# A change to a kernel

A Trainium2 kernel in raw Bass. Each change is traced through the code before it is run; then its result is given, and at the end why.

## The inputs

From the reference program:

~~~python
kernel_name = 'mk_adaln_ffn_d1_seqx_r4_ae4c08'
~~~

The reference program's inputs, by name, type and shape:

~~~text
x: float32 [2, 1024, 256]
itok_BxS_0_999: int32 [2, 1024]
itok_BxS_0_4: int32 [2, 1024]
cond_512: float32 [2, 128]
cond_64: float32 [2, 64]
fside_Bx32_0: float32 [2, 32]
mask_BxS_ik0: int32 [2, 1024]
L0_cond_pw_g: float32 [250, 256]
L0_cond_pw_b: float32 [250, 256]
L0_cond_cp_g: float32 [5, 256]
L0_cond_cp_b: float32 [5, 256]
L0_cond_tm_g: float32 [5, 256]
L0_cond_tm_b: float32 [5, 256]
L0_cond_ms_g: float32 [3, 256]
L0_cond_ms_b: float32 [3, 256]
L0_cond_mem_W1: float32 [128, 256]
L0_cond_mem_b1: float32 [256]
L0_cond_mem_W2: float32 [256, 256]
L0_cond_mem_b2: float32 [256]
L0_cond_mem_g: float32 [256]
L0_cond_mem_be: float32 [256]
L0_cond_noi_W1: float32 [64, 256]
L0_cond_noi_b1: float32 [256]
L0_cond_noi_W2: float32 [256, 256]
L0_cond_noi_b2: float32 [256]
L0_cond_noi_g: float32 [256]
L0_cond_noi_be: float32 [256]
L0_cond_res_W1: float32 [32, 256]
L0_cond_res_b1: float32 [256]
L0_cond_res_W2: float32 [256, 256]
L0_cond_res_b2: float32 [256]
L0_cond_res_g: float32 [256]
L0_cond_res_be: float32 [256]
L0_cond_int_W1: float32 [1536, 256]
L0_cond_int_b1: float32 [256]
L0_cond_int_W2: float32 [256, 256]
L0_cond_int_b2: float32 [256]
L0_cond_int_g: float32 [256]
L0_cond_int_be: float32 [256]
L0_cond_aw: float32 [6]
L0_ffn_Wg: float32 [8, 256]
L0_ffn_W1: float32 [8, 512, 256]
L0_ffn_b1: float32 [8, 512]
L0_ffn_A1: float32 [8, 16, 256]
L0_ffn_B1: float32 [8, 512, 16]
L0_ffn_W2: float32 [8, 256, 512]
L0_ffn_b2: float32 [8, 256]
L0_ffn_A2: float32 [8, 16, 512]
L0_ffn_B2: float32 [8, 256, 16]
L0_ffn_W3: float32 [8, 512, 256]
L0_ffn_b3: float32 [8, 512]
L0_ffn_A3: float32 [8, 16, 256]
L0_ffn_B3: float32 [8, 512, 16]
~~~

## The kernel

This version passes the check below. Parts that the changes do not touch are left out, as marked.

~~~python
from collections import namedtuple
from contextlib import ExitStack
import numpy as np
import concourse.bass as bass
from concourse import mybir
F32 = mybir.dt.float32
F16 = mybir.dt.float16
BF16 = mybir.dt.bfloat16
I32 = mybir.dt.int32
U32 = mybir.dt.uint32
ALU = mybir.AluOpType
ACT = mybir.ActivationFunctionType
AX_X = mybir.AxisListType.X
P = 128
T, D, H, E, R, K = 2048, 256, 512, 8, 16, 2
DC, HC = D // P, H // P
TILES = T // P
KB = 2
BT = KB * P
NB = T // BT
NBATCH = 2
SLOT_TILES = (T * K) // P + E - 1
PAD = P
# ... lines 24 to 31 stand in the diff
NKIND = 3
ROWS = 96
NET_S, NET_B1 = 0, NKIND * NBATCH
NET_INT, NET_W1 = NET_B1 + 3 * DC, NET_B1 + 4 * DC
NET_W2 = NET_W1 + 3 * D
NET = NET_W2 + 3 * DC * D
ds = bass.ds
def build(nc, a, out):
    with ExitStack() as ctx:
        def sb(name, shape, dt):
            return ctx.enter_context(nc.sbuf_tensor(name, shape, dt))
        def psum(name, shape, dt=F32):
# ... lines 44 to 51 stand in the diff
        ident16 = sb("ident16", [P, P], F16)
        ones16 = sb("ones16", [P, P], F16)
        before = sb("before", [P, P], F16)
        before8 = sb("before8", [P, E, E], F32)
        iota_p = sb("iota_p", [P, P], F16)
        iota_e = sb("iota_e", [P, E], F32)
        iota_s = sb("iota_s", [P, SLOT_TILES], F32)
        token1 = sb("token1", [P, K, TILES], F32)
        pad_row = sb("pad_row", [P, 1], F32)
        top = sb("top", [P, TILES * 8], F32)
# ... lines 62 to 78 left out
        bias_blk = part(NB * DC)
# ... lines 80 to 90 left out
        u_split = part(KB * D, F16).rearrange("p (k n) -> p k n", k=KB)
# ... lines 92 to 95 left out
        lora_k = part(LORA // 2, F16)
# ... lines 97 to 114 left out
        lo5 = w_lo[:, 3 * WE + 2 * LORA:6 * WE].bitcast(F32)
        hi5 = w_hi[:, 3 * WE + 2 * LORA:6 * WE].bitcast(F32)
# ... lines 117 to 132 left out
        mlp_h = net_small[:, 0:12].rearrange("p (k c b) -> p k c b", k=3, c=DC)
# ... lines 134 to 140 left out
        lora_f = w_lo[:, 3 * WE:3 * WE + 2 * LORA].bitcast(F32)
        lora_h = w_hi[:, 3 * WE:3 * WE + LORA]
        lora_l = w_hi[:, 3 * WE + LORA:3 * WE + 2 * LORA]
        at[0] = 0
        biases = part(E * BE)
        rows_in = [part(D, F16) for _ in range(2)]
        rowsT = [part(D, F16) for _ in range(2)]
        h1_sb = [part(H) for _ in range(2)]
        h3_sb = [part(H) for _ in range(2)]
        silu_sb = [part(H) for _ in range(2)]
        g_sb = [part(H) for _ in range(2)]
        gT_hi = [part(H // 2, F16) for _ in range(2)]
        gT_lo = [part(H // 2, F16) for _ in range(2)]
# ... lines 154 to 162 left out
        picked = part((TILES + 1) * E // 2, F16).rearrange("p (j e) -> p j e", e=E)
# ... lines 164 to 182 left out
        gate_h = part(K * TILES // 2, F16).rearrange("p (k j) -> p k j", k=K)
        in_tile = part(NC_ * SLOT_TILES).rearrange("p (n s) -> p n s", n=NC_)
        col_hot = part(NC_ * P // 2, F16).rearrange("p (n c) -> p n c", n=NC_)
        tile_val = part(NC_ * 3 * SLOT_TILES // 2, F16).rearrange("p (n v s) -> p n v s", n=NC_, v=3)
# ... lines 187 to 193 left out
        ps_rowsT = [bank[4][:, 0:256].bitcast(F16), bank[5][:, 0:256].bitcast(F16)]
        ps_gT, ps_y = bank[6], bank[7]
        block = ctx.enter_context(nc.Block())
        def after(engine, semaphore, count):
            if not isinstance(count, int) or count > 0:
                engine.wait_ge(semaphore, count)
        def before_plain(engine, semaphore, count):
            engine.wait_ge(semaphore, count)
            if not isinstance(count, int):
                engine.sem_inc(S.passed, 1)
        def experts_of(engine, i):
            if isinstance(i, int):
                first, n = max(i - 2, 0), min(i + 2, SLOT_TILES) - max(i - 2, 0)
            else:
                first, n = i - 2, 4
            _, e = nc.values_load_multi_w_load_instructions(tile_expert[0:1, ds(first, n)], engines=(engine,),
# ... lines 210 to 212 left out
            missing = 2 - i if isinstance(i, int) and i < 2 else 0
            return [None] * missing + list(e) + [None] * 4
        @block.sync
        def _(sp):
            x_v = a.x.rearrange("(j p) d -> p j d", p=P)
            xt_v = x_tok.rearrange("p (j d) -> p j d", d=D)
            sp.dma_start(path_ids, a.path_ids).then_inc(S.ids_in, 16)
            sp.dma_start(xt_v[:, 0:2 * KB, :], x_v[:, 0:2 * KB, :]).then_inc(S.x_first, 16)
            sp.dma_start(ids_i[0:ROWS, :], a.onehot_ids).then_inc(S.onehot_ids_in, 16)
            w1_v = a.int_W1.rearrange("(c p) n -> p c n", p=P)
# ... lines 223 to 228 stand in the diff
            sp.dma_start(xT[:, :, 0:2 * BT], xT_v[:, :, 0:2 * BT]).then_inc(S.xT_first, 16)
            def load_weights(e, parts):
                for p in parts:
# ... lines 232 to 269 stand in the diff
            sp.wait_ge(S.u_lo, NB)
            sp.wait_ge(S.w_lo, E * HALVES)
            sp.wait_ge(S.u_out, 16 * NB)
            sp.dma_start(biases, a.biases.partition_broadcast(P)).then_inc(S.biases_in, 16)
            sp.wait_ge(S.added0, 16 * ((SLOT_TILES + 1) // 2))
            sp.wait_ge(S.added1, 16 * (SLOT_TILES // 2))
        @block.gpsimd
        def _(pool):
            eq, gt = ALU.not_equal, ALU.is_gt
# ... lines 279 to 291 left out
            def gather_path(b):
                if not isinstance(b, int) or b:
                    pool.wait_ge(S.h_pre, b)
                n = b + 1
                pool.tensor_copy(path_now, path_ids[:, ds(b * KB, KB)]).then_inc(S.path_now, 1)
                before_plain(pool, S.path_now, n)
                for k in range(KB):
                    pool.indirect_dma_start(pw_rows[:, k, :], None, a.path_tab,
                                            bass.IndirectOffsetOnAxis(ap=path_now[:, k:k + 1], axis=0)
                                            ).then_inc(S.path_in, 16)
# ... lines 302 to 306 left out
            def rstd_x(b):
                rstd(x_mv[:, :, 1], x_ve, x_rs, S.x_mv, (b + 1) * KB, S.x_ve, S.x_rstd, b + 1)
            def rstd_h(b):
                rstd(h_mv[:, :, 1], h_ve, h_rs, S.h_mv, (b + 1) * KB, S.h_ve, S.h_rstd, b + 1)
            def rstd_c(b):
                rstd(c_mv[:, :, 1], c_ve, c_rs, S.c_mv, (b + 1) * KB, S.c_ve, S.c_rstd, b + 1)
            def low_part(e, h):
                n = e * HALVES + h
                pool.wait_ge(S.w_hi, n + 1)
                pool.tensor_tensor(w_lo[:, ds(e * WE + h * HALF, HALF)], w_full[h % 3],
                                   w_hi[:, ds(e * WE + h * HALF, HALF)], ALU.subtract).then_inc(S.w_lo, 1)
            def scale_u(b):
                pool.wait_ge(S.chat, (b + 1) * KB)
                after(pool, S.uT_ps, b)
                after(pool, S.u_lo, b)
# ... lines 322 to 326 left out
            pool.wait_ge(S.ids_in, 16)
            gather_path(0)
            pool.iota(iota_p[:, :], [[1, P]], base=0, channel_multiplier=0,
                      allow_small_or_imprecise_dtypes=True).then_inc(S.const, 1)
            pool.iota(iota_e[:, :], [[1, E]], base=0, channel_multiplier=0,
                      allow_small_or_imprecise_dtypes=True).then_inc(S.const, 1)
            pool.iota(iota_s[:, :], [[1, SLOT_TILES]], base=0, channel_multiplier=0,
                      allow_small_or_imprecise_dtypes=True).then_inc(S.const, 1)
            pool.iota(token1[:, :, :], [[0, K], [P, TILES]], base=1, channel_multiplier=1,
                      allow_small_or_imprecise_dtypes=True).then_inc(S.const, 1)
            pool.iota(pad_row[:, :], [[0, 1]], base=T + 1, channel_multiplier=1,
                      allow_small_or_imprecise_dtypes=True).then_inc(S.const, 1)
            pool.memset(ones16[:, :], 1.0).then_inc(S.const, 1)
# ... lines 340 to 372 stand in the diff
                after(pool, (S.rowsT_ps0, S.rowsT_ps1)[v], h)
                n = i + 1
                pool.tensor_copy(gather_now[v], slot_rows[:, ds(i, 1), 0]).then_inc(S.gather_now, 1)
                before_plain(pool, S.gather_now, n)
                pool.indirect_dma_start(rows_in[v], None, u_rows,
                                        bass.IndirectOffsetOnAxis(ap=gather_now[v], axis=0)
                                        ).then_inc((S.rows0, S.rows1)[v], 16)
            def add_rows(i, h, v):
                after(pool, (S.added1, S.added0)[v], 16 * (h + v))
                n = i + 1
                pool.tensor_copy(scatter_now[v], slot_rows[:, ds(i, 1), 1]).then_inc(S.scatter_now, 1)
                pool.wait_ge(S.scatter_now, n)
                before_plain(pool, S.y_gated, n)
                pool.indirect_dma_start(out, bass.IndirectOffsetOnAxis(ap=scatter_now[v], axis=0),
                                        y_gated[v], None, compute_op=ALU.add
                                        ).then_inc((S.added0, S.added1)[v], 16)
            pool.wait_ge(S.u_out, 16 * NB)
            pool.wait_ge(S.slot_rows, 2)
            pool.wait_ge(S.out_in, 32)
# ... lines 392 to 398 left out
            with pool.Fori(1, turns) as m:
# ... lines 400 to 403 left out
                add_rows(i, i // 2, i % 2)
                if i + ahead < SLOT_TILES:
                    gather_rows(i + ahead, (i + ahead) // 2, (i + ahead) % 2)
        @block.scalar
        def _(act):
            act.dma_start(aw_sb, a.aw.partition_broadcast(P)).then_inc(S.aw_in, 16)
            act.dma_start(gain_f, a.gains).then_inc(S.gain_in, 16)
            act.dma_start(shift_Z, a.shiftZ.rearrange("(c p) k r -> p c k r", p=P)).then_inc(S.shift_in, 16)
            act.dma_start(lora_f, a.lora).then_inc(S.lora_in, 16)
# ... lines 413 to 424 stand in the diff
                    act.activation(mlp_h[:, k, c, :], ps_lora[:, (k * DC + c) * 2:(k * DC + c) * 2 + 2], ACT.Silu,
                                   bias=mlp_b1[:, k, c:c + 1]).then_inc(S.mlp_h, 1)
            def high_part(e, h):
                n = e * HALVES + h
                act.wait_ge(S.w_sum, n + 1)
                act.copy(w_hi[:, ds(e * WE + h * HALF, HALF)], w_full[h % 3]).then_inc(S.w_hi, 1)
            def copy_T(b):
                act.wait_ge(S.xT_ps, b + 1)
                after(act, S.prod_s, b)
                act.copy(xhT, ps_xT[:, :]).then_inc(S.xhT, 1)
                act.wait_ge(S.hT_ps, b + 1)
                after(act, S.prod_h, b)
                act.copy(hhT, ps_hT[:, :]).then_inc(S.hhT, 1)
            def hidden(b):
                act.wait_ge(S.l1_ps, b + 1)
                after(act, S.l2_ps, b)
                for c in range(DC):
                    act.activation(zT[:, c, :], ps_l1[:, c * BT:(c + 1) * BT], ACT.Silu,
                                   bias=bias_blk[:, ds(b * DC + c, 1)]).then_inc(S.zT, 1)
            def u_high(b):
                act.wait_ge(S.u, b + 1)
                after(act, S.u_out, 16 * b)
                act.copy(u_split[:, :, 0:D], u).then_inc(S.u_hi, 1)
            def copy_uT(b):
                act.wait_ge(S.uT_ps, b + 1)
                after(act, S.lg_ps, b)
                act.copy(uT_sb, ps_u[:, :]).then_inc(S.uT, 1)
# ... lines 452 to 468 stand in the diff
            block_of(1)
            with act.Fori(2, NB - 1) as b:
                block_of(b)
            block_of(NB - 1, last=True)
            u_high(NB - 1)
            copy_uT(NB - 1)
            act.wait_ge(S.gap, 1)
            act.activation(e2, gap, ACT.Exp).then_inc(S.e2, 1)
            def copy_rowsT(i, v):
                act.wait_ge((S.rowsT_ps0, S.rowsT_ps1)[v], i[1] + 1)
                after(act, S.h3_ps, i[0] - 1)
                act.copy(rowsT[v], ps_rowsT[v]).then_inc(S.rowsT, 1)
# ... lines 481 to 483 left out
            def gT_high(i, v):
                act.wait_ge(S.gT_ps, i[0] + 1)
                after(act, S.y_ps, i[0] - 1)
                act.copy(gT_hi[v], ps_gT[:, :]).then_inc(S.gT_hi, 1)
            def gated(i, v):
                act.wait_ge(S.y, i[0] + 1)
                after(act, (S.added0, S.added1)[v], 16 * i[1])
                act.activation(y_gated[v], y_sb[v], ACT.Copy, scale=slot_gate[:, ds(i[0], 1)]).then_inc(S.y_gated, 1)
# ... lines 492 to 506 left out
            with act.Fori(2, 2 + turns) as m:
# ... lines 508 to 512 left out
        def _(dve):
            mul, add, sub = ALU.mult, ALU.add, ALU.subtract
            def norm_x(b):
                n = (b + 1) * KB
                for k in range(KB):
                    dve.bn_stats(x_st[:, 6 * k:6 * k + 6], x_tok[:, ds((b * KB + k) * D, D)]).then_inc(S.x_st, 1)
                before_plain(dve, S.x_st, n)
                for k in range(KB):
                    dve.bn_aggr(x_mv[:, k, :], x_st[:, 6 * k:6 * k + 6]).then_inc(S.x_mv, 1)
            def norm_h(b):
                n = (b + 1) * KB
                dve.wait_ge(S.x_rstd, b + 1)
                after(dve, S.xT_ps, b)
                for k in range(KB):
                    dve.tensor_scalar(xh[:, k, :], x_tok[:, ds((b * KB + k) * D, D)], x_mv[:, k, 0:1],
                                      x_rs[:, k:k + 1], sub, mul).then_inc(S.xhat, 1)
                dve.wait_ge(S.xhat, (b + 1) * KB)
                dve.wait_ge(S.path_in, (b + 1) * KB * 16)
                after(dve, S.hT_ps, b)
                dve.tensor_tensor(hh, xh, pw_rows[:, :, 0:D], mul).then_inc(S.h_scaled, 1)
                dve.wait_ge(S.h_scaled, b + 1)
                dve.tensor_tensor(hh, hh, pw_rows[:, :, D:], add).then_inc(S.h_pre, 1)
                dve.wait_ge(S.h_pre, b + 1)
                for k in range(KB):
                    dve.bn_stats(h_st[:, 6 * k:6 * k + 6], hh[:, k, :]).then_inc(S.h_st, 1)
                before_plain(dve, S.h_st, n)
                for k in range(KB):
                    dve.bn_aggr(h_mv[:, k, :], h_st[:, 6 * k:6 * k + 6]).then_inc(S.h_mv, 1)
            def finish_h(b):
                dve.wait_ge(S.h_rstd, b + 1)
                for k in range(KB):
                    dve.tensor_scalar(hh[:, k, :], hh[:, k, :], h_mv[:, k, 0:1], h_rs[:, k:k + 1],
                                      sub, mul).then_inc(S.hhat, 1)
            def products_x(b):
                dve.wait_ge(S.xhT, b + 1)
                dve.wait_ge(S.gt_ps, b + 1)
                after(dve, S.l1_ps, b)
# ... lines 550 to 552 left out
            def products_h(b):
                dve.wait_ge(S.hhT, b + 1)
                dve.wait_ge(S.gh_ps, b + 1)
                dve.tensor_tensor(prod_h, hhT, ps_g0[:, :], mul).then_inc(S.prod_h, 1)
            def second_layer(b):
                n = (b + 1) * KB
                dve.wait_ge(S.l2_ps, b + 1)
                after(dve, S.u_scaled, b)
# ... lines 561 to 568 left out
            def norm_c(b):
                dve.wait_ge(S.c_rstd, b + 1)
                for k in range(KB):
                    dve.tensor_scalar(c_sb[:, k, :], c_sb[:, k, :], c_mv[:, k, 0:1], c_rs[:, k:k + 1],
                                      sub, mul).then_inc(S.chat, 1)
# ... lines 574 to 576 left out
            def top_two(b):
                n = (b + 1) * KB
                dve.wait_ge(S.lg_ps, b + 1)
                after(dve, S.top_e, b * 2)
# ... lines 581 to 589 left out
                dve.tensor_copy(top[:, ds(b * KB * 8, KB * 8)], top_now).then_inc(S.top_e, 1)
                dve.tensor_copy(top_e[:, ds(b * KB * 8, KB * 8)], top_e_now).then_inc(S.top_e, 1)
            def merge(e, h):
                n = e * HALVES + h
                dve.wait_ge(S.lora_ps, n + 1)
                dve.wait_ge((S.w1s_in, S.w3s_in, S.w2s_in)[h // 2], (e + 1) * 16)
                after(dve, S.w_lo, n - 2)
                dve.scalar_tensor_tensor(w_full[h % 3], w_stage[h // 2][:, (h % 2) * HALF:(h % 2 + 1) * HALF],
                                         WSCALE, ps_lora[:, :], mul, add).then_inc(S.w_sum, 1)
# ... lines 599 to 608 left out
            dve.wait_ge(S.aw_in, 16)
            dve.tensor_reduce(aw_m, aw_sb, AX_X, ALU.max, negate=True).then_inc(S.aw_max, 1)
            dve.wait_ge(S.x_first, 16)
            norm_x(0)
# ... lines 613 to 622 left out
            dve.wait_ge(S.mixw, 2)
            dve.wait_ge(S.gain_in, 16)
            for k, w in enumerate((0, 1, 5)):
                dve.tensor_scalar(gain_f[:, k, :], gain_f[:, k, :], mixw[0:ROWS, w:w + 1], None, mul).then_inc(S.gain_s, 1)
            dve.wait_ge(S.shift_in, 16)
            for k, w in enumerate((0, 1, 5)):
                dve.tensor_scalar(shift_Z[:, :, k, :], shift_Z[:, :, k, :], mixw[:, w:w + 1], None, mul).then_inc(S.shift_z, 1)
            norm_h(0)
            dve.wait_ge(S.onehot_ids_in, 16)
# ... lines 632 to 637 stand in the diff
            split_table(slice(NKIND, NKIND + 1), 1)
            dve.wait_ge(S.w1x_in, 16)
            dve.tensor_scalar(wx, int_w1[:, 4:6, :], mixw[:, 2:3], None, mul).then_inc(S.wx, 1)
            for n in (3, 4):
                dve.wait_ge(S.wx, n - 2)
# ... lines 643 to 648 stand in the diff
                dve.wait_ge(S.net_rows_in, 16)
                dve.tensor_tensor(v[:, 0:2, :], ps_u[0:NBATCH, :].rearrange("p (k n) -> p k n", k=2),
                                  mlp_b2[0:NBATCH, 0:2, :], add).then_inc(S.v, 1)
                dve.tensor_tensor(v[:, 2, :], ps_l2[0:NBATCH, 0:D], mlp_b2[0:NBATCH, 2, :], add).then_inc(S.v, 1)
                dve.wait_ge(S.v, 2)
                for k in range(3):
                    dve.bn_stats(mlp_st[0:NBATCH, k, :], v[:, k, :]).then_inc(S.v_st, 1)
                dve.wait_ge(S.v_st, 3)
                for k in range(3):
                    dve.bn_aggr(mlp_mv[0:NBATCH, k, :], mlp_st[0:NBATCH, k, :]).then_inc(S.v_mv, 1)
            def networks_norm():
# ... lines 660 to 667 left out
                dve.wait_ge(S.v, 7)
                for k in range(3):
                    dve.tensor_scalar(v[:, k, :], v[:, k, :], mixw[0:NBATCH, 2 + k:3 + k], None, mul).then_inc(S.v, 1)
                dve.wait_ge(S.vT_ps, 1)
                dve.tensor_copy(mlp_vT, ps_l2[:, D:D + 12].rearrange("p (k b) -> p k b", b=NBATCH)).then_inc(S.vT, 1)
                dve.wait_ge(S.bias_ps, 1)
                for bat in range(NBATCH):
                    for c in range(DC):
                        n = NB // NBATCH
# ... lines 677 to 718 stand in the diff
            top_two(NB - 1)
            dve.wait_ge(S.const, 10)
            top3 = top[:, :].rearrange("p (j n) -> p j n", n=8)
            tope3 = top_e[:, :].rearrange("p (j n) -> p j n", n=8)
            dve.wait_ge(S.top_e, 2 * NB)
            dve.wait_ge(S.w_lo, E * HALVES)
            dve.wait_ge(S.u_out, 16 * NB)
            ie = iota_e[:, :].unsqueeze(1).to_broadcast([P, TILES, E])
            for k in range(K):
# ... lines 728 to 774 left out
            for n, val in enumerate((token1[:, :, :], gate_h, gate_f)):
# ... lines 776 to 794 left out
            inv = 1.0 / WSCALE
            def h1_of(i, v, at):
                dve.wait_ge(S.h1_ps, i + 1)
                after(dve, S.silu, i - 1)
                dve.scalar_tensor_tensor(h1_sb[v], ps_h1[v][:, :], inv, biases[:, ds(at, H)], mul, add).then_inc(S.h1, 1)
            def g_of(i, v, at):
                dve.wait_ge(S.h3_ps, i + 1)
                dve.scalar_tensor_tensor(h3_sb[v], ps_h3[v][:, :], inv, biases[:, ds(at + H, H)], mul, add).then_inc(S.h3, 1)
                dve.wait_ge(S.h3, i + 1)
                dve.wait_ge(S.silu, i + 1)
                after(dve, S.gT_ps, i - 1)
# ... lines 806 to 809 left out
            def y_of(i, v, at):
                dve.wait_ge(S.y_ps, i + 1)
                after(dve, S.y_gated, i - 1)
                dve.scalar_tensor_tensor(y_sb[v], ps_y[:, 0:D], inv, biases[:, ds(at + 2 * H, D)], mul, add).then_inc(S.y, 1)
# ... lines 814 to 832 left out
            with dve.Fori(2, 2 + turns) as m:
# ... lines 834 to 837 left out
        def _(pe):
            def transpose_T(b):
                for src, ready, freed, dst, done in ((xh, S.xhat, S.xhT, ps_xT, S.xT_ps),
                                                     (hh, S.hhat, S.hhT, ps_hT, S.hT_ps)):
                    pe.wait_ge(ready, (b + 1) * KB)
                    after(pe, freed, b)
                    for k in range(KB):
                        for c in range(DC):
                            last = pe.transpose(dst[:, c * BT + k * P:c * BT + (k + 1) * P],
                                                src[:, k, c * P:(c + 1) * P], ident[:, :])
                    last.then_inc(done, 1)
            def gains(b, kind, dst, freed, n, done):
                after(pe, freed, n)
                for c in range(DC):
                    last = pe.matmul(dst[:, c * BT:(c + 1) * BT], gain_tab[:, kind, c * P:(c + 1) * P],
                                     onehot[:, ds(b * BT, BT)], start=True, stop=True)
# ... lines 854 to 869 stand in the diff
            def layer1(b, c, between):
                hid = slice(c * P, (c + 1) * P)
                o = ps_l1[:, c * BT:(c + 1) * BT]
                if c == 0:
                    after(pe, S.zT, b * DC)
                for n in range(DC):
                    pe.matmul(o, wx[:, n, hid], xT[:, n, ds(b * BT, BT)], start=(n == 0), stop=False)
                pe.matmul(o, gain_tab[:, 3, hid], onehot[:, ds(b * BT, BT)], start=False, stop=False)
                for prod, ready, w in ((prod_t, S.prod_t, 2), (prod_s, S.prod_s, 10), (prod_h, S.prod_h, 0)):
                    if c == 0:
                        pe.wait_ge(ready, b + 1)
                    for n in range(DC):
                        last = pe.matmul(o, int_w1[:, w + n, hid], prod[:, n * BT:(n + 1) * BT],
                                         start=False, stop=(w == 0 and n == DC - 1))
                    if w == 2:
                        between()
                if c == DC - 1:
                    last.then_inc(S.l1_ps, 1)
            def layer2(b):
                pe.wait_ge(S.zT, (b + 1) * DC)
                after(pe, S.c, b)
# ... lines 891 to 895 left out
            def transpose_u(b):
                pe.wait_ge(S.u, b + 1)
                after(pe, S.lg, b)
# ... lines 899 to 909 left out
            def gains_ts(b):
                gains(b, 1, ps_g0, S.prod_h, b, S.gt_ps)
                gains(b, 2, ps_g1, S.prod_s, b, S.gs_ps)
            def gains_h(b):
                gains(b, 0, ps_g0, S.prod_t, b + 1, S.gh_ps)
            pe.wait_ge(S.w1_in, 32)
            pe.wait_ge(S.shift_z, 3)
            for n, (k, c) in enumerate((k, c) for k in range(NKIND) for c in range(DC)):
# ... lines 918 to 920 left out
            pe.wait_ge(S.net_in, 16)
            for k, n in enumerate((128, 64, 32)):
                for c in range(DC):
                    last = pe.matmul(ps_lora[:, (k * DC + c) * 2:(k * DC + c) * 2 + 2], mlp_w1[0:n, k, c * P:(c + 1) * P],
                                     mlp_s[0:n, k, :], start=True, stop=True)
            last.then_inc(S.mlp_h_ps, 1)
            pe.wait_ge(S.gain_s, 4)
            pe.wait_ge(S.const, 1)
            transpose_T(0)
            pe.wait_ge(S.tab, 10)
            pe.wait_ge(S.onehot, 1)
            gains_ts(0)
            gains_h(0)
            pe.wait_ge(S.xT_first, 16)
            pe.wait_ge(S.wx, 3)
            def networks_layer2():
                pe.wait_ge(S.mlp_h, 6)
                for k in range(3):
                    o = ps_u[0:NBATCH, k * D:(k + 1) * D] if k < 2 else ps_l2[0:NBATCH, 0:D]
                    for c in range(DC):
                        last = pe.matmul(o, mlp_h[:, k, c, :], mlp_w2[:, k, c, :], start=(c == 0), stop=(c == DC - 1))
                last.then_inc(S.mlp_o_ps, 1)
            def networks_bias():
                pe.wait_ge(S.v, 10)
                for n in range(3 * DC):
                    last = pe.transpose(ps_l2[:, D + 2 * n:D + 2 * n + 2], mlp_v[0:NBATCH, n // DC, (n % DC) * P:(n % DC + 1) * P],
                                        ident[0:NBATCH, 0:NBATCH])
                last.then_inc(S.vT_ps, 1)
                pe.wait_ge(S.vT, 1)
                for c in range(DC):
                    for n in range(3 * DC):
                        last = pe.matmul(ps_u[:, c * NBATCH:(c + 1) * NBATCH], int_w1[:, 4 + n, c * P:(c + 1) * P],
                                         mlp_vT[:, n, :], start=(n == 0), stop=(n == 3 * DC - 1))
# ... lines 954 to 963 stand in the diff
                lora(b, 2)
# ... lines 965 to 979 stand in the diff
            pe.wait_ge(S.xT_rest, 16)
            with pe.Fori(2, NB - 1) as b:
                block_of(b)
            block_of(NB - 1, last=True)
            transpose_u(NB - 1)
            logits(NB - 1)
            pe.wait_ge(S.const_d, 2)
            pe.wait_ge(S.const, 10)
            pe.wait_ge(S.picked, 2)
# ... lines 989 to 1000 left out
            def rows_T(i, h, v):
                pe.wait_ge((S.rows0, S.rows1)[v], 16 * (h + 1))
                after(pe, S.rowsT, i - 1)
# ... lines 1004 to 1006 left out
            def first_layer(i, v, at):
                pe.wait_ge(S.rowsT, i + 1)
                for w, bank_, freed, done in ((0, ps_h1[v], S.h1, S.h1_ps), (DC * H, ps_h3[v], S.h3, S.h3_ps)):
                    after(pe, freed, i - 1)
                    passes = [(part_, c, w_) for c in range(DC) for part_, w_ in ((0, w_hi), (0, w_lo), (DC, w_hi))]
                    for n, (part_, c, w_) in enumerate(passes):
                        last = pe.matmul(bank_[:, :], rowsT[v][:, (part_ + c) * P:(part_ + c + 1) * P],
                                         w_[:, ds(at + (w + c * H), H)], start=(n == 0), stop=(n == len(passes) - 1))
                    last.then_inc(done, 1)
            def g_T(i, v):
                pe.wait_ge(S.g, i + 1)
                after(pe, S.gT_lo, i)
# ... lines 1019 to 1021 left out
            def second_layer(i, v, at):
                pe.wait_ge(S.gT_lo, i + 1)
                after(pe, S.y, i)
                passes = [(g_, c, w_) for c in range(HC) for g_, w_ in ((gT_hi, w_hi), (gT_hi, w_lo), (gT_lo, w_hi))]
                for n, (g_, c, w_) in enumerate(passes):
                    last = pe.matmul(ps_y[:, 0:D], g_[v][:, c * P:(c + 1) * P], w_[:, ds(at + (2 * DC * H + c * D), D)],
# ... lines 1028 to 1042 left out
                    if not peeled or i + v < SLOT_TILES + 2:
                        step(i + v, h, v, e[2 + v], e[v], peeled)
            pe.wait_ge(S.tile_expert, 1)
            pe.wait_ge(S.w_lo, E * HALVES)
            rows_T(0, 0, 0)
            pair(0, 0, peeled=True)
            pair(2, 1, peeled=True)
            turns = (SLOT_TILES - 5) // 2
            with pe.Fori(2, 2 + turns) as m:
                pair(m * 2, m)
# ... lines 1053 to 1059 stand in the diff
prod_t prod_s prod_h xhT hhT l1_ps l2_ps zT u_hi u_lo uT_ps uT lg_ps lg bias_blk gap e2 rowsT_ps0 rowsT_ps1
rowsT h1_ps h3_ps h1 h3 silu gT_ps gT_hi gT_lo g y_ps y
x_st x_mv xhat h_scaled h_pre h_st h_mv hhat gt_ps gs_ps gh_ps c c_st c_mv chat top top_i top_e
const_d row16 onehot mixw shift_z gain_s wx shift_ps tab mlp_o_ps v v_st v_mv vT_ps vT bias_ps
chosen picked gate place_ps tiles place in_tile tile_val col_hot started tile_expert slots_ps slot_v
lora_ps passed
"""
REGION = 27808
def kernel(**inputs):
    import concourse.bacc as _bacc
    from concourse.bass_utils import run_bass_kernel_spmd as _run
    i = {k.replace("L0_cond_", "").replace("L0_ffn_", ""): np.asarray(v) for k, v in inputs.items()}
    f = np.ascontiguousarray
# ... lines 1073 to 1075 left out
    x = f(i["x"].reshape(T, D))
    er = lambda w: w.reshape(E * R, -1)
    arrays = {
        "x": x, "xT": f(x.T),
        "path_ids": f(i["itok_BxS_0_999"].reshape(TILES, P).T),
        "onehot_ids": f(np.tile(np.repeat(np.stack([i["itok_BxS_0_4"].reshape(T), i["mask_BxS_ik0"].reshape(T)]),
                                          16, axis=0), (3, 1))),
        "path_tab": f(np.concatenate([i["pw_g"], i["pw_b"]], axis=1)),
        "aw": f(i["aw"]),
        "int_W1": f(i["int_W1"]), "int_w2g": f(np.concatenate([i["int_W2"], i["Wg"].T], axis=1)),
# ... lines 1086 to 1094 stand in the diff
    for k, name in enumerate(("cp", "tm", "ms")):
        g, b = i[name + "_g"], i[name + "_b"]
        for r in range(16 * (k // 2), ROWS, 32):
            gains[r:r + len(g), k], shifts[:, k, r:r + len(b)] = g, b.T
    arrays["gains"], arrays["shiftZ"] = gains, shifts
    net = np.zeros((P, NET), np.float32)
    names = ("mem", "noi", "res")
    for k, (name, s) in enumerate(zip(names, ("cond_512", "cond_64", "fside_Bx32_0"))):
        w1 = i[name + "_W1"]
        net[:len(w1), NET_S + k * NBATCH:NET_S + (k + 1) * NBATCH] = i[s].T
# ... lines 1105 to 1109 left out
    arrays["net_rows"] = f(np.concatenate([i[name + part] for part in ("_b2", "_g", "_be") for name in names]))
    nc = _bacc.Bacc("TRN2", target_bir_lowering=False, num_devices=1)
    aps = {k: nc.dram_tensor(f"in_{k}", v.shape, mybir.dt.from_np(v.dtype), kind="ExternalInput").ap()
           for k, v in arrays.items()}
    out = nc.dram_tensor("out_rows", (T + PAD, D), F32, kind="ExternalOutput").ap()
# ... lines 1115 to 1118 left out
~~~

## The check

Each version is built for the chip and then run in the instruction-level simulator with its race detector on. The run must end, and the outputs must be finite and agree with the reference within bounds. A version can fail by a data race, a semaphore race, a deadlock, NaN or inf, wrong values, a read of memory that it has not written, or a refusal by the build. The simulator fills memory that was never written with NaN and refuses most reads of bytes that still belong to an earlier tile. The race detector takes semaphore waits and drains, with what follows from them, as order. Queue order serves between TensorE's matmuls and transposes, except in the row-tile case below; on another engine it does not order a compute instruction's write after an earlier compute instruction's read, whatever the distance. It also counts as data races, when nothing orders them, two engines on one PSUM bank and 32-partition quadrant, reads included; two matmuls from different row tiles of one tiling mode into one bank and quadrant; and two Pool instructions in which different Q7 cores both read or both write the same 16 partitions, the cores being counted from each operand's start partition. A wait on an engine's compute instruction covers its earlier compute instructions. Most reads of SBUF or PSUM bytes last written under another tensor's name are refused, padding included.

## Change 1, to the kernel above

~~~diff
--- before.py
+++ after.py
@@ -24,8 +24,9 @@
 WE = 2 * D * H // P + D * H // P
 HALF = 512
 HALVES = WE // HALF
-LORA = 2 * D + H + 2 * H + D
-LA = 2 * D + H
+LA13, LB, LA2 = slice(0, 2 * D), slice(2 * D, 2 * D + 2 * H + D), slice(2 * D + 2 * H + D, 3 * D + 3 * H)
+LORA = LA2.stop
+LK13 = 2 * D + 2 * H
 BE = 2 * H + D
 WSCALE = 64.0
 EPS = 1e-5
@@ -44,8 +45,7 @@
             return ctx.enter_context(nc.psum_tensor(name, shape, dt))
         S = namedtuple("Semaphores", SEMAPHORES)(*[ctx.enter_context(nc.semaphore(n)) for n in SEMAPHORES.split()])
         u_rows = nc.dram_tensor("u_rows", (T, 2 * D), F16, kind="Internal").ap()
-        lora_hi_d = nc.dram_tensor("lora_hi_d", (P, LORA), F16, kind="Internal").ap()
-        lora_lo_d = nc.dram_tensor("lora_lo_d", (P, LORA), F16, kind="Internal").ap()
+        lora_d = nc.dram_tensor("lora_d", (E, 3, R, LORA), F16, kind="Internal").ap()
         w_hi = sb("w_hi", [P, E * WE], F16)
         w_lo = sb("w_lo", [P, E * WE], F16)
         ident = sb("ident", [P, P], F32)
@@ -223,6 +223,7 @@
             sp.dma_start(int_w1[:, 0:4, :], w1_v[:, 0:4, :]).then_inc(S.w1_in, 16)
             sp.dma_start(int_w1[:, 10:12, :], w1_v[:, 10:12, :]).then_inc(S.w1_in, 16)
             sp.dma_start(int_w1[:, 4:10, :], w1_v[:, 4:10, :]).then_inc(S.w1x_in, 16)
+            sp.dma_start(xt_v[:, 2 * KB:3 * KB, :], x_v[:, 2 * KB:3 * KB, :]).then_inc(S.x_third, 16)
             sp.dma_start(net, a.net).then_inc(S.net_in, 16)
             sp.dma_start(net_rows[0:NBATCH, :], a.net_rows.partition_broadcast(NBATCH)).then_inc(S.net_rows_in, 16)
             xT_v = a.xT.rearrange("(c p) t -> p c t", p=P)
@@ -232,38 +233,47 @@
                     w = (a.W1T, a.W3T, a.W2T)[p]
                     after(sp, S.w_sum, (e - 1) * HALVES + 2 * p + 2)
                     sp.dma_start(w_stage[p], w[ds(e * P, P), :]).then_inc((S.w1s_in, S.w3s_in, S.w2s_in)[p], 16)
-            def load_lora(e):
-                after(sp, S.lora_ps, e * HALVES)
-                hi, lo = lora_hi_d[ds(e * R, R), :], lora_lo_d[ds(e * R, R), :]
-                sp.dma_start(lora_k[0:R, :], hi).then_inc(S.lora_k_in, 16)
-                sp.dma_start(lora_k[R:2 * R, 0:LA], hi[:, 0:LA]).then_inc(S.lora_k_in, 16)
-                sp.dma_start(lora_k[R:2 * R, LA:], lo[:, LA:]).then_inc(S.lora_k_in, 16)
-                sp.dma_start(lora_k[2 * R:3 * R, 0:LA], lo[:, 0:LA]).then_inc(S.lora_k_in, 16)
-                sp.dma_start(lora_k[2 * R:3 * R, LA:], hi[:, LA:]).then_inc(S.lora_k_in, 16)
+            def load_lora(e, columns, used):
+                sp.wait_ge(S.lora_ps, (e - 1) * HALVES + used)
+                sp.dma_start(lora_k[0:3 * R, columns], lora_rows[ds(e * 3 * R, 3 * R), columns]
+                             ).then_inc(S.lora_k13_in if used == 4 else S.lora_k2_in, 16)
             def store_rows(b):
                 after(sp, S.u_lo, b + 1)
                 sp.dma_start(u_rows[ds(b * BT, BT), :].rearrange("(k p) n -> p k n", p=P),
                              u_split).then_inc(S.u_out, 16)
-            def load_expert(e):
-                load_weights(e, (0, 1))
-                load_lora(e)
+            def load_expert(e, rows):
+                load_weights(e, (0,))
+                load_lora(e, slice(0, LK13), 4)
+                load_weights(e, (1,))
+                if rows:
+                    store_rows(e - 2)
+                load_lora(e, slice(LK13, LORA), 6)
                 load_weights(e, (2,))
             load_weights(0, (0,))
+            lora_rows = lora_d.rearrange("e q r n -> (e q r) n")
+            sp.wait_ge(S.lora_hi, 2)
+            high = ((0, slice(0, LORA)), (1, LA13), (1, LA2), (2, LB))
+            low = ((1, LB), (2, LA13), (2, LA2))
+            for q, columns in high:
+                sp.dma_start(lora_k[q * R:(q + 1) * R, columns], lora_h[0:R, columns]).then_inc(S.lora_k0_in, 16)
+            load_weights(0, (1,))
+            sp.wait_ge(S.lora_lo, 2)
+            for q, columns in low:
+                sp.dma_start(lora_k[q * R:(q + 1) * R, columns], lora_l[0:R, columns]).then_inc(S.lora_k0_in, 16)
+            load_weights(0, (2,))
             sp.dma_start(int_w2g, a.int_w2g.rearrange("(c p) n -> p c n", p=P)).then_inc(S.int_w2_in, 16)
             sp.dma_start(norm_flat, a.norm_rows.partition_broadcast(P)).then_inc(S.norm_in, 16)
-            load_weights(0, (1, 2))
-            sp.wait_ge(S.lora_lo, 2)
-            sp.dma_start(lora_lo_d, lora_l).then_inc(S.lora_d_out, 16)
-            sp.wait_ge(S.lora_d_out, 32)
-            load_lora(0)
-            sp.dma_start(xt_v[:, 2 * KB:, :], x_v[:, 2 * KB:, :]).then_inc(S.x_rest, 16)
+            for src, parts in ((lora_h, high), (lora_l, low)):
+                for q, columns in parts:
+                    sp.dma_start(lora_d[:, q, :, columns], src[:, columns]).then_inc(S.lora_d_out, 16)
+            sp.dma_start(xt_v[:, 3 * KB:, :], x_v[:, 3 * KB:, :]).then_inc(S.x_rest, 16)
             sp.dma_start(xT[:, :, 2 * BT:], xT_v[:, :, 2 * BT:]).then_inc(S.xT_rest, 16)
-            load_expert(1)
+            sp.wait_ge(S.lora_d_out, 16 * 7)
+            load_expert(1, rows=False)
             sp.dma_start(out[0:T, :], a.x).then_inc(S.out_in, 16)
             sp.dma_start(out[T:T + PAD, :], a.x[0:PAD, :]).then_inc(S.out_in, 16)
             with sp.Fori(2, E) as e:
-                load_expert(e)
-                store_rows(e - 2)
+                load_expert(e, rows=True)
             store_rows(NB - 2)
             store_rows(NB - 1)
             sp.wait_ge(S.lg, NB)
@@ -340,33 +350,38 @@
             rstd_x(0)
             rstd_h(0)
             gather_path(1)
+            rstd_x(1)
             pool.wait_ge(S.lora_hi, 2)
-            for n, part_ in enumerate((slice(0, LA), slice(LA, LORA))):
-                pool.tensor_tensor(lora_l[:, part_], lora_f[:, part_], lora_h[:, part_], ALU.subtract).then_inc(S.lora_lo, 1)
-            def block_of(b, first=False, last=False, paths=True):
+            for half in (slice(0, LORA // 2), slice(LORA // 2, LORA)):
+                pool.tensor_tensor(lora_l[:, half], lora_f[:, half], lora_h[:, half], ALU.subtract).then_inc(S.lora_lo, 1)
+            rstd_h(1)
+            gather_path(2)
+            def block_of(b, first=False, norms=True, paths=True):
                 if not first:
                     rstd_c(b - 1)
-                if not last:
-                    rstd_x(b + 1)
                 low_part(b, 0)
                 if first:
                     rstd(mlp_mv[0:NBATCH, :, 1], v_ve[0:NBATCH, :], v_rs[0:NBATCH, :], S.v_mv, 3, S.v_ve, S.v_rstd, 1)
                 else:
                     scale_u(b - 1)
-                if not last:
-                    rstd_h(b + 1)
-                for h in range(1, 4):
-                    low_part(b, h)
+                if norms:
+                    rstd_x(b + 2)
+                low_part(b, 1)
+                low_part(b, 2)
+                if norms:
+                    rstd_h(b + 2)
+                low_part(b, 3)
                 if paths:
-                    gather_path(b + 2)
-                for h in range(4, HALVES):
-                    low_part(b, h)
+                    gather_path(b + 3)
+                low_part(b, 4)
+                low_part(b, 5)
             block_of(0, first=True)
             block_of(1)
-            with pool.Fori(2, NB - 2) as b:
+            with pool.Fori(2, NB - 3) as b:
                 block_of(b)
-            block_of(NB - 2, paths=False)
-            block_of(NB - 1, last=True, paths=False)
+            block_of(NB - 3, paths=False)
+            block_of(NB - 2, norms=False, paths=False)
+            block_of(NB - 1, norms=False, paths=False)
             rstd_c(NB - 1)
             scale_u(NB - 1)
             def gather_rows(i, h, v):
@@ -413,12 +428,11 @@
             act.wait_ge(S.aw_max, 1)
             act.activation(aw_e, aw_sb, ACT.Exp, bias=aw_m, accum_out=aw_s).then_inc(S.aw_exp, 1)
             act.wait_ge(S.lora_in, 16)
-            act.activation(lora_f[:, 0:LA], lora_f[:, 0:LA], ACT.Copy, scale=WSCALE).then_inc(S.lora_scaled, 1)
-            act.copy(lora_h[:, LA:], lora_f[:, LA:]).then_inc(S.lora_hi, 1)
-            act.wait_ge(S.lora_scaled, 1)
-            act.copy(lora_h[:, 0:LA], lora_f[:, 0:LA]).then_inc(S.lora_hi, 1)
-            act.wait_ge(S.lora_hi, 2)
-            act.dma_start(lora_hi_d, lora_h).then_inc(S.lora_d_out, 16)
+            for n, columns in enumerate((LA13, LA2)):
+                act.activation(lora_f[:, columns], lora_f[:, columns], ACT.Copy, scale=WSCALE).then_inc(S.lora_scaled, 1)
+            act.wait_ge(S.lora_scaled, 2)
+            for half in (slice(0, LORA // 2), slice(LORA // 2, LORA)):
+                act.copy(lora_h[:, half], lora_f[:, half]).then_inc(S.lora_hi, 1)
             act.wait_ge(S.mlp_h_ps, 1)
             for k in range(3):
                 for c in range(DC):
@@ -452,17 +466,17 @@
             copy_T(0)
             def block_of(b, first=False, last=False):
                 high_part(b, 0)
+                if not last:
+                    copy_T(b + 1)
+                high_part(b, 1)
                 if not first:
                     u_high(b - 1)
-                high_part(b, 1)
+                high_part(b, 2)
                 if first:
                     act.wait_ge(S.bias_blk, DC * NBATCH)
                 hidden(b)
-                high_part(b, 2)
                 if not first:
                     copy_uT(b - 1)
-                if not last:
-                    copy_T(b + 1)
                 for h in range(3, HALVES):
                     high_part(b, h)
             block_of(0, first=True)
@@ -632,6 +646,7 @@
             dve.wait_ge(S.row16, 2)
             dve.tensor_scalar(onehot, ids_i[0:ROWS, :], row16_f[0:ROWS, :], None, ALU.is_equal).then_inc(S.onehot, 1)
             finish_h(0)
+            norm_x(1)
             split_table(slice(0, NKIND), 0)
             dve.wait_ge(S.shift_ps, 1)
             dve.tensor_copy(gain_f[:, 3, :], ps_hT[0:ROWS, 0:D]).then_inc(S.gain_s, 1)
@@ -643,6 +658,8 @@
                 dve.scalar_tensor_tensor(wx, int_w1[:, 2 * n:2 * n + 2, :], mixw[:, n:n + 1], wx, mul, add).then_inc(S.wx, 1)
             products_x(0)
             products_h(0)
+            norm_h(1)
+            finish_h(1)
             v = mlp_v[0:NBATCH, :, :]
             def networks_add():
                 dve.wait_ge(S.mlp_o_ps, 1)
@@ -677,42 +694,44 @@
                         dst = bias_blk.rearrange("p (b c) -> p b c", c=DC)[:, bat * n:(bat + 1) * n, c]
                         src = ps_u[:, c * NBATCH + bat:c * NBATCH + bat + 1].to_broadcast([P, n])
                         dve.tensor_scalar(dst, src, int_b1[:, c:c + 1], None, add).then_inc(S.bias_blk, 1)
-            def block_of(b, first=False, last=False):
+            def block_of(b, first=False, norms=True, last=False):
                 if not first:
                     second_layer(b - 1)
-                if not last:
-                    norm_x(b + 1)
-                if not first:
-                    norm_c(b - 1)
                 merge(b, 0)
                 if first:
                     networks_add()
-                if not last:
-                    norm_h(b + 1)
+                    dve.wait_ge(S.x_third, 16)
+                else:
+                    norm_c(b - 1)
+                if norms:
+                    norm_x(b + 2)
                 merge(b, 1)
                 if first:
                     networks_norm()
-                if not last:
-                    finish_h(b + 1)
+                if norms:
+                    norm_h(b + 2)
                 merge(b, 2)
                 if not first:
                     u_low(b - 1)
                 if not last:
                     products_x(b + 1)
                 merge(b, 3)
+                if not last:
+                    products_h(b + 1)
+                if norms:
+                    finish_h(b + 2)
+                merge(b, 4)
                 if not first:
                     top_two(b - 1)
-                if not last:
-                    products_h(b + 1)
-                merge(b, 4)
                 merge(b, 5)
             block_of(0, first=True)
             dve.wait_ge(S.x_rest, 16)
             dve.wait_ge(S.norm_in, 16)
             block_of(1)
-            with dve.Fori(2, NB - 1) as b:
+            with dve.Fori(2, NB - 2) as b:
                 block_of(b)
-            block_of(NB - 1, last=True)
+            block_of(NB - 2, norms=False)
+            block_of(NB - 1, norms=False, last=True)
             second_layer(NB - 1)
             norm_c(NB - 1)
             u_low(NB - 1)
@@ -854,16 +873,18 @@
                 last.then_inc(done, 1)
             def lora(e, h):
                 n = e * HALVES + h
-                if h == 0:
-                    pe.wait_ge(S.lora_k_in, 80 * (e + 1))
+                if isinstance(e, int) and e == 0:
+                    pe.wait_ge(S.lora_k0_in, 16 * 7)
+                elif h in (0, 4):
+                    pe.wait_ge(S.lora_k13_in if h == 0 else S.lora_k2_in, 16 * e)
                 after(pe, S.w_sum, n)
                 if h < 4:
-                    a0, b0 = (h // 2) * D + (h % 2) * P, LA + (h // 2) * H
+                    a0, b0 = (h // 2) * D + (h % 2) * P, LB.start + (h // 2) * H
                     last = pe.matmul(ps_lora[:, :], lora_k[0:3 * R, a0:a0 + P], lora_k[0:3 * R, b0:b0 + H],
                                      start=True, stop=True)
                 else:
                     for c in range(2):
-                        a0, b0 = 2 * D + ((h % 2) * 2 + c) * P, LA + 2 * H
+                        a0, b0 = LA2.start + ((h % 2) * 2 + c) * P, LB.start + 2 * H
                         last = pe.matmul(ps_lora[:, c * D:(c + 1) * D], lora_k[0:3 * R, a0:a0 + P],
                                          lora_k[0:3 * R, b0:b0 + D], start=True, stop=True)
                 last.then_inc(S.lora_ps, 1)
@@ -954,10 +975,12 @@
                 last.then_inc(S.bias_ps, 1)
                 pe.wait_ge(S.int_w2_in, 16)
             def block_of(b, first=False, last=False):
-                layer1(b, 0, lambda: None)
+                layer1(b, 0, lambda: first and pe.wait_ge(S.mlp_h, 6) or lora(b, 0))
                 if first:
                     networks_layer2()
-                lora(b, 0)
+                if not last:
+                    transpose_T(b + 1)
+                    gains_ts(b + 1)
                 layer1(b, 1, lambda: lora(b, 1))
                 if first:
                     networks_bias()
@@ -965,15 +988,12 @@
                 if not first:
                     transpose_u(b - 1)
                 if not last:
-                    transpose_T(b + 1)
-                    gains_ts(b + 1)
+                    gains_h(b + 1)
                 lora(b, 3)
                 layer2(b)
                 lora(b, 4)
                 if not first:
                     logits(b - 1)
-                if not last:
-                    gains_h(b + 1)
                 lora(b, 5)
             block_of(0, first=True)
             block_of(1)
@@ -1053,7 +1073,7 @@
             for i in range(4 + 2 * turns, SLOT_TILES + 2, 2):
                 pair(i, i // 2, peeled=True)
 SEMAPHORES = """
-ids_in x_first aw_in onehot_ids_in w1_in w1x_in x_rest net_in net_rows_in xT_first xT_rest int_w2_in norm_in out_in lora_scaled w1s_in w3s_in w2s_in lora_k_in
+ids_in x_first aw_in onehot_ids_in w1_in w1x_in x_rest net_in net_rows_in xT_first xT_rest int_w2_in norm_in out_in lora_scaled w1s_in w3s_in w2s_in x_third lora_k0_in lora_k13_in lora_k2_in
 u_out biases_in added0 added1 const0 const path_now path_in x_ve h_ve c_ve v_ve x_rstd h_rstd c_rstd v_rstd
 w_sum w_hi w_lo u_scaled u gather_now rows0 rows1 scatter_now y_gated slot_rows slot_gate
 aw_max aw_exp shift_in gain_in lora_in lora_hi lora_lo lora_d_out mlp_h_ps mlp_h xT_ps hT_ps
@@ -1086,9 +1106,9 @@
         "norm_rows": f(np.concatenate([i["int_b2"], i["int_g"], i["int_be"]])),
         "W1T": by_chunk(i["W1"].transpose(0, 2, 1)), "W3T": by_chunk(i["W3"].transpose(0, 2, 1)),
         "W2T": by_chunk(i["W2"].transpose(0, 2, 1)),
-        "lora": f(np.concatenate([er(i["A1"]), er(i["A3"]), er(i["A2"]),
-                                  er(i["B1"].transpose(0, 2, 1)), er(i["B3"].transpose(0, 2, 1)),
-                                  er(i["B2"].transpose(0, 2, 1))], axis=1)),
+        "lora": f(np.concatenate([er(i["A1"]), er(i["A3"]), er(i["B1"].transpose(0, 2, 1)),
+                                  er(i["B3"].transpose(0, 2, 1)), er(i["B2"].transpose(0, 2, 1)),
+                                  er(i["A2"])], axis=1)),
         "biases": f(np.concatenate([i["b1"], i["b3"], i["b2"]], axis=1).reshape(-1)),
     }
     gains, shifts = np.zeros((ROWS, 4, D), np.float32), np.zeros((D, NKIND, ROWS), np.float32)
~~~

### Trace

1. The hunks, in order.
- Constants: `LA13` = 0:512, `LB` = 512:1792, `LA2` = 1792:2304, `LORA` = 2304, `LK13` = 1536.
- DRAM: `lora_hi_d` and `lora_lo_d` become `lora_d` (E, 3, R, LORA).
- Sync: new `x_third` load; `load_lora` in two column parts; expert 0 filled from SBUF by 7 DMAs; 7 DMAs to `lora_d`; `store_rows` moved into `load_expert`.
- Pool: `rstd_x(1)`, `rstd_h(1)`, `gather_path(2)` early; blocks work on b+2 and b+3.
- ACT: scale and copy split by new columns; `copy_T`, `u_high` moved.
- DVE: norms run two blocks ahead; products, `top_two` and `norm_c` moved.
- PE: new waits and columns in `lora`; `lora(b, 0)` goes inside `layer1(b, 0)`; `transpose_T`, `gains_ts`, `gains_h` moved.
- Semaphores: one removed, four added. Host: `lora` column order changed.

2. Column layout. The host gives A1, A3 (0:512), B1, B3 (512:1536), B2 (1536:1792), A2 (1792:2304). PE for h<4 reads A at (h//2)*256+(h%2)*128 and B at 512+(h//2)*512, all below 1536 = `LK13`. For h=4,5 it reads A2 from 1792 and B2 from 512+1024 = 1536. The last A2 slice ends at 1792+3*128+128 = 2304. ACT scales `LA13` and `LA2`, the A factors only. The layouts agree.

3. Is the three-way split still hi*hi + hi*lo + lo*hi? `high` = (0, all), (1, LA13), (1, LA2), (2, LB); `low` = (1, LB), (2, LA13), (2, LA2). A rows are hi, hi, lo; B rows are hi, lo, hi. The sum is right, and 4+3 = 7 DMAs cover all 48 rows by 2304 columns. `wait_ge(S.lora_k0_in, 16 * 7)` needs every increment, so no partial count satisfies it.

4. DRAM path. The same seven pieces go to `lora_d[:, q, :, columns]`, with 8*16 = 128 source rows, row e*16+r matching expert e. The write and source views have shapes [8,16,n] and [128,n]; element counts and row-major order agree. The Trainium skill does not say whether a builder demands equal ranks, so a small doubt remains. `sp.wait_ge(S.lora_d_out, 16 * 7)` precedes `load_expert(1, ...)`, so the reads follow landed writes. The skill page on DMA says same-queue DMAs are not ordered and completion is the full semaphore count; that full count is waited for.

5. Can a reload overwrite `lora_k` in use? For e=1, part 1 waits `lora_ps >= 0+4`: matmuls h=0..3 are complete. Part 2 waits 6. PE waits `lora_k13_in >= 16` at (1,0) and `lora_k2_in >= 16` at (1,4). For e=4 the waits are 22 and 24, and PE waits 64 and 64. For e=7 they are 40 and 42, then 112. Each earlier load on a semaphore was consumed by PE before the next is issued, so increments do not mix.

6. Overlay with `w_hi` and `w_lo`. `lora_h` and `lora_l` start at 3*WE and 3*WE + LORA. `high_part(3, 0)` needs `w_sum` 19, whose merge needs `w1s_in` 64, issued by sync after the `lora_d_out` wait. `low_part(3, 0)` needs `w_hi` 19. The DMA readers and the subtraction are finished.

7. Token data. `norm_x(1)` reads tiles 2,3, covered by `x_first`. `norm_x(2)` reads tiles 4,5, and DVE waits `x_third` 16. `norm_x(3)` in block 1 follows `x_rest`, which loads tiles 6 on. DVE blocks 0,1, loop 2..5, then 6 and 7 without norms give norms 2..7. Pool runs 0,1, loop 2..4, 5, 6, 7; gathers in blocks 0..4 give 3..7, with 0,1,2 done earlier. Both totals are eight.

8. Does the deeper lead overwrite a live buffer? `norm_h(b+2)` waits `xT_ps` and `hT_ps` >= b+2, set by `transpose_T(b+1)` in PE block b, before `lora(b, 1)`. DVE reaches `norm_h` after `merge(b, 1)`. `x_mv` was last read by `norm_h(b+1)`, which waits for its own `xhat`. `h_mv` was read by `finish_h(b+1)`, whose `hhat` is implied by `hT_ps`. `pw_rows` is refilled for b+3 only after `h_pre >= b+3`. Pool rewrites `x_rs` after `x_mv` (b+3)*2, which covers the earlier DVE read. No hazard remains here.

9. Startup order. Sync stops on `lora_lo` 2; Pool computes it after `rstd_x(1)`, which needs `x_mv` 4 from DVE's `norm_x(1)`, after `finish_h(0)`. That needs `h_rstd` 1, earlier on Pool. The printed DVE waits there on sync's loads are for inputs issued before sync stops. Pool's `rstd_h(1)` needs `norm_h(1)`, after `products_h(0)`; PE issues `gains_h(0)` before its block loop and ACT issues `copy_T(0)`. No cycle is printed.

10. A middle trip, b=3. PE: `lora(3,0)` waits `w_sum` 18 and `lora_k13_in` 48. `transpose_T(4)` needs `hhat` 10 from `finish_h(4)` in DVE block 2. `gains_ts(4)` waits `prod_h` and `prod_s` 4, from block 2. After `lora(3,2)`, `gains_h(4)` waits `prod_t` 5; DVE's `products_x(4)` follows `merge(3,2)` and needs `l1_ps` 4, already produced. `products_h(4)` then needs `gh_ps` 5, before PE's `lora(3,3)`. ACT's `hidden(3)` needs `l1_ps` 4; `copy_uT(2)` needs `uT_ps` 3, issued before `gains_h(4)`. `logits(2)` precedes `lora(3,5)` and DVE's `top_two(2)` sits between merges 4 and 5. `merge(3,4)` waits `w_lo` 20, i.e. `low_part(3,1)`, behind `scale_u(2)` and `rstd_x(5)`, whose inputs DVE produced before `merge(3,1)`. All of it advances.

11. Sync in that trip: `store_rows(1)` waits `u_lo` 2, from DVE block 2, and supplies `u_out` 32 for `u_high(2)` in ACT block 3. Its preceding waits, `lora_ps` 16 and `w_sum` 16, are from expert 2. At the end the loop stores 0..5, then 6 and 7. `u_out` reaches 128.

12. The lambda: `first and pe.wait_ge(S.mlp_h, 6) or lora(b, 0)`. In block 0 the wait is emitted, protecting `ps_lora`, which ACT reads for `mlp_h`. `lora(0, 0)` follows only if the wait call returns a false value such as None. Were it a true object, `lora(0, 1)` would wait `w_sum` 1 while `merge(0, 0)` waits `lora_ps` 1: a deadlock. The printed lines never use a return value of `wait_ge`, and the Trainium skill does not say what it returns. For later blocks `first` is False and `lora` runs. With None, both wait and matmul come in the right order.

13. PSUM. `ps_l1` stays open across the inserted `lora` matmul; its target is the separately named `ps_lora`, and `after(pe, S.w_sum, n)` protects its reader. The bank assignment lines are left out. Networks' use of `ps_u` and `ps_l2` is read before `bias_blk`, which gates `hidden(0)` and so `layer2(0)`.

14. Weighing. No race or cycle follows from the printed lines. The riskiest new access is the split reload of `lora_k`, closed by `sp.wait_ge(S.lora_ps, (e - 1) * HALVES + used)`. The remaining doubts are the truth value of `wait_ge` (a hang) and the unequal DMA ranks (a refusal). The forecast is a pass, with deadlock through the lambda as the main alternative.

Verdict before the run: it passes the check (chance of passing: 73 in 100).

### Result

The version deadlocked.

~~~text
DeadlockException: Deadlock detected!
simulate(): machine quiescent with 54 timeline(s) still parked — deadlock:
  core 0 I-1118: parked on SemWait { wait: SyncWait { sync_type: semaphore, id: 240, ant_name: Some("lora_ps"), wait_mode: sem_ge_imm, wait_value: Some(1), wait_reg: None }, receive_overhead_ns: 11 }
  core 0 I-2048: parked on SemWait { wait: SyncWait { sync_type: semaphore, id: 138, ant_name: Some("w_sum"), wait_mode: sem_ge_imm, wait_value: Some(1), wait_reg: None }, receive_overhead_ns: 29 }
  core 0 I-231: parked on SemWait { wait: SyncWait { sync_type: semaphore, id: 139, ant_name: Some("w_hi"), wait_mode: sem_ge_imm, wait_value: Some(1), wai
~~~

## Trying a fix

Step 12 names this fault: the lambda's `or lora(b, 0)` is skipped when `pe.wait_ge` returns a true object. It fits the message's parks on `lora_ps` 1, `w_sum` 1 and, before the cut, `w_hi` 1. The repair must emit wait and matmul unconditionally in sequence.

~~~diff
--- before.py
+++ after.py
@@ -976,5 +976,9 @@
                 pe.wait_ge(S.int_w2_in, 16)
             def block_of(b, first=False, last=False):
-                layer1(b, 0, lambda: first and pe.wait_ge(S.mlp_h, 6) or lora(b, 0))
+                def lora_first():
+                    if first:
+                        pe.wait_ge(S.mlp_h, 6)
+                    lora(b, 0)
+                layer1(b, 0, lora_first)
                 if first:
                     networks_layer2()
~~~

Block 0 now emits the `mlp_h` wait and then `lora(0, 0)`, so `lora_ps` reaches 1 and `merge(0, 0)` can raise `w_sum`. Later blocks emit the same code as before. The `ps_lora` reader stays protected, and no count changes. The risk is a second fault hidden by the early stop, such as a race in moved norms or in left-out bank sharing. The printed waits show no further cycle, so a pass is more likely. Chance of passing: 80 in 100.

The patched version passed the check.

The pass confirms that the skipped `lora(0, 0)` was the fault. The patch cures it: `lora_first` makes both calls in order and gives up nothing of the change. It leaves the repeated `pe.wait_ge(S.mlp_h, 6)` in `networks_layer2`, which is redundant and harmless, and no second place needs mending. The return value of `wait_ge` was not printed; the pass bears out a true one. The patched version was not run on a chip.

## Why change 1 failed

The deciding rule is Python's evaluation of `and`/`or`, found in the code: with `first` True and a true result on the left, the right side of `or` is never called. Before the change nothing hung on a return value: `lora(b, 0)` stood as a statement of its own after `networks_layer2()`, whose first line is the `mlp_h` wait.

A chip would likely hang as well (not run): the Trainium skill's page on debugging hangs lists unsatisfiable semaphore waits as a cause.

The trace in hindsight. Step 12 found the right line and the right cycle. It then went on "With None, both wait and matmul come in the right order", and step 14 forecast a pass on that unchecked value.

The printed code gave evidence against None. Engine calls here return objects: the results of `pe.matmul(...)` and `pe.transpose(...)` are kept in `last` for `last.then_inc(...)`, and `act.copy(...)` is chained in the same way. Apart from the lambda itself, no printed line relies on an engine call returning None; step 12's "The printed lines never use a return value of `wait_ge`" overlooks that the lambda uses one. That does not prove the case for `wait_ge`, but it made a true object the likelier reading.

Step 14's "No race or cycle follows from the printed lines" held only if the wait returned a false value. The semaphore values of steps 5, 6, 10 and 11 hold for calls that are actually made. The patched version, in which `lora(0, 0)` is called, passes.

To carry over. When a change puts an engine call inside an `and`/`or` expression, work out which calls are made for each truth value of its result, and expect an object, since the builder's other calls return one. A skipped producer leaves its semaphore short by its increment, here one.
